# A change to a kernel

A Trainium2 kernel in raw Bass for eight cores. Each change is traced through the code before it is run; then its result is given, and at the end why.

## The inputs

From the reference program:

~~~python
kernel_name = 'mk_conv_preact_d1_conv_nhwc64_936563'
_drawn_inputs = setup_inputs
def setup_inputs(seed: int = 0):
    np.random.seed(seed)
    _w = jnp.asarray
    def _rec_inputs():
        import jax
        import jax.numpy as jnp
        _gk = jax.random.key(seed)
        x = -1.504e-05 + 0.9999 * jax.random.normal(jax.random.fold_in(_gk, 1), (1024, 64, 14, 64), jnp.float32)
        return x
    x = _rec_inputs()
    def _L0_conv_setup():
        import jax, jax.numpy as jnp
        import numpy as np
        EMB = 64
        SEQ = 14
        C = 64
        B = 1024
        LN_EPS = 1e-05
        key = jax.random.key(seed)
        ks = jax.random.split(key, 8)
        s = 1.0 / np.sqrt(EMB)
        return {'x': jax.random.normal(ks[0], (B, C, SEQ, EMB), dtype=jnp.float32), 'w_c': jax.random.normal(ks[1], (SEQ, SEQ), dtype=jnp.float32) * (1.0 / np.sqrt(SEQ)), 'Wq': jax.random.normal(ks[2], (EMB, EMB), dtype=jnp.float32) * s, 'bq': jax.random.normal(ks[3], (EMB,), dtype=jnp.float32) * 0.01, 'Wk': jax.random.normal(ks[4], (EMB, EMB), dtype=jnp.float32) * s, 'bk': jax.random.normal(ks[5], (EMB,), dtype=jnp.float32) * 0.01, 'Wv': jax.random.normal(ks[6], (EMB, EMB), dtype=jnp.float32) * s, 'bv': jax.random.normal(ks[7], (EMB,), dtype=jnp.float32) * 0.01, 'ln_g': jnp.ones((SEQ,), dtype=jnp.float32), 'ln_b': jnp.zeros((SEQ,), dtype=jnp.float32)}
    _L0_conv_all = _L0_conv_setup()
    _L0_conv_in = {k: v for k, v in _L0_conv_all.items() if k in ('w_c', 'Wq', 'bq', 'Wk', 'bk', 'Wv', 'bv', 'ln_g', 'ln_b', )}
    del _L0_conv_all
    return {
        "x": x,
        "L0_conv_w_c": _L0_conv_in["w_c"],
        "L0_conv_Wq": _L0_conv_in["Wq"],
        "L0_conv_bq": _L0_conv_in["bq"],
        "L0_conv_Wk": _L0_conv_in["Wk"],
        "L0_conv_bk": _L0_conv_in["bk"],
        "L0_conv_Wv": _L0_conv_in["Wv"],
        "L0_conv_bv": _L0_conv_in["bv"],
        "L0_conv_ln_g": _L0_conv_in["ln_g"],
        "L0_conv_ln_b": _L0_conv_in["ln_b"],
    }
def setup_inputs(seed=0):
    import zlib
    import numpy as np
    out = dict(_drawn_inputs(seed))
    spreads = {'L0_conv_ln_g': (1.0, 0.6), 'L0_conv_ln_b': (0.0, 2.0)}
    factors = {'L0_conv_bq': 57.636, 'L0_conv_bk': 64.0, 'L0_conv_bv': 5.651}
    for name, (base, spread) in spreads.items():
        noise = np.random.default_rng([zlib.crc32(name.encode()), seed]).standard_normal(out[name].shape)
        drawn = base * np.exp(spread * noise) if base else spread * noise
        out[name] = jnp.asarray(drawn.astype(out[name].dtype))
    for name, factor in factors.items():
        out[name] = (out[name] * factor).astype(out[name].dtype)
    return out
~~~

## The kernel

This version passes the check below.

~~~python
from contextlib import ExitStack
import numpy as np
import concourse.bass as bass
from concourse import mybir
F32 = mybir.dt.float32
ALU = mybir.AluOpType
ACT = mybir.ActivationFunctionType
AX_X = mybir.AxisListType.X
CORES = 8
P = 128
QUAD = 32
PAIR = 2
SETS = 2
SIDES = 2
UNIT = 2
SIDE_BLOCKS = 8
FOUR = 64
OWN, OTHER = 0, 1
X_SLOTS = 16
XS_SLOTS = 4
W_SLOTS = 4
RES_SLOTS = 4
B_SLOTS = 16
BD_SLOTS = 2
Z_LAG = 7
O_LAG = 8
STATS_LEAD = 5
GN_PAIRS = 2
GN_GROUP = 2
GN_EPS = 1e-5
LN_EPS = 1e-5
def conv_preact_kernel(nc, x_t, x_rows, consts, out_t, SEQ, EMB):
    NP, _, COLS = x_t.shape
    ROWS = PAIR * SEQ
    DATA = 2 * ROWS
    GROUPS = COLS // DATA
    HALF = GROUPS // 2 * DATA
    N = GROUPS
    BLOCKS = SIDE_BLOCKS
    NB = UNIT * N
    NU = NP // UNIT
    SCALE = float(EMB) ** -0.5
    assert NP % UNIT == 0 and NP % GN_PAIRS == 0 and UNIT == GN_PAIRS and GROUPS == 2 * BLOCKS
    TALL = QUAD * (SETS - 1) + ROWS
    assert SETS * EMB == P and ROWS <= QUAD and DATA <= FOUR and HALF <= 448 and UNIT * N * SEQ <= 448
    with ExitStack() as ctx:
        def sb(name, shape, dt=F32):
            return ctx.enter_context(nc.sbuf_tensor(name, shape, dt))
        def psum(name, shape):
            return ctx.enter_context(nc.psum_tensor(name, shape, F32))
        def sem(name):
            return ctx.enter_context(nc.semaphore(name))
        layout, width = const_layout(SEQ, EMB, NB)
        const = sb("const", [P, width])
        part = {name: const[0:rows, at:at + n] for name, (at, rows, n) in layout.items()}
        aw = sb("aw", [P, 2, EMB])
        a_bd = sb("a_bd", [P, P])
        w_col = sb("w_col", [P, 1])
        g_all = sb("g_all", [P, NB, SEQ])
        b_all = sb("b_all", [P, NB, SEQ])
        half_all = part["half"].rearrange("p (n s) -> p n s", s=PAIR)
        minus_half = sb("minus_half", [P, 2, GN_PAIRS])
        three = sb("three", [P, NB])
        ln_eps = sb("ln_eps", [P, 1])
        xt = sb("xt", [P, X_SLOTS, COLS])
        res = sb("res", [P, RES_SLOTS, 2 * HALF])
        xs = sb("xs", [P, XS_SLOTS, SETS, BLOCKS, EMB])
        a_wts = sb("a_wts", [P, W_SLOTS, EMB])
        v_wts = sb("v_wts", [P, W_SLOTS, EMB])
        zt = sb("zt", [P, 2, 2, HALF])
        hbd = sb("hbd", [P, 2, 2 * GROUPS, SETS, QUAD])
        stats = sb("stats", [P, 2, SIDES, 6])
        moments = sb("moments", [P, 2, GN_PAIRS, 2])
        gnsq = sb("gnsq", [P, 2, GN_PAIRS])
        gvar = sb("gvar", [P, 2, GN_PAIRS])
        gve = sb("gve", [P, 2, GN_PAIRS])
        gneg = sb("gneg", [P, 2, B_SLOTS])
        gscale = sb("gscale", [P, 2, B_SLOTS])
        gshift = sb("gshift", [P, B_SLOTS])
        h_bias = sb("h_bias", [P, B_SLOTS])
        o_bias = sb("o_bias", [P, B_SLOTS])
        en = sb("en", [P, 2, 2, UNIT, BLOCKS, PAIR, SEQ])
        esum = sb("esum", [P, NB])
        cent = sb("cent", [P, NB, SEQ])
        cg = sb("cg", [P, NB, SEQ])
        sq = sb("sq", [P, NB, SEQ])
        ssum = sb("ssum", [P, NB])
        lve = sb("lve", [P, NB])
        lln = sb("lln", [P, NB])
        lrs0 = sb("lrs0", [P, NB])
        nw = [sb(f"nw{n}", [P, NB]) for n in range(3)]
        lrs = sb("lrs", [P, NB])
        t1 = sb("t1", [P, NB, SEQ])
        t2 = sb("t2", [P, NB, SEQ])
        tmax = sb("tmax", [P, NB])
        t3 = sb("t3", [P, NB, SEQ])
        ex = sb("ex", [P, NB, SEQ])
        den = sb("den", [P, NB])
        rden = sb("rden", [P, NB])
        rden_s = sb("rden_s", [P, NB, PAIR])
        att = sb("att", [P, NB, QUAD])
        att_t = sb("att_t", [P, 2, 2, UNIT, BLOCKS, QUAD])
        att_bd = sb("att_bd", [P, BD_SLOTS, SETS, 2, UNIT, BLOCKS, QUAD])
        ps_h = psum("ps_h", [P, SIDES, 512])
        ps_z = psum("ps_z", [P, 2, 512])
        ps_e = psum("ps_e", [P, 512])
        ps_m = psum("ps_m", [P, 512])
        ps_o = psum("ps_o", [P, 2, 512])
        mixed = ps_m[:, 0:NB * SEQ].rearrange("p (n k) -> p n k", k=SEQ)
        at_small = NB * SEQ
        at_bias = at_small + 4 * GN_PAIRS
        group_moments = ps_m[:, at_small:at_bias].rearrange("p (o n t) -> p o n t", o=2, t=2)
        h_sums = ps_m[:, at_bias:at_bias + GN_PAIRS]
        o_sums = ps_m[:, at_bias + GN_PAIRS:at_bias + 2 * GN_PAIRS]
        const_loaded = sem("const_loaded")
        cleared = sem("cleared")
        scaled = sem("scaled")
        weights_mm = sem("weights_mm")
        weights_done = sem("weights_done")
        xt_loaded = [sem(f"xt_loaded{k}") for k in range(X_SLOTS)]
        stored = [sem(f"stored{k}") for k in range(RES_SLOTS)]
        att_moved = [sem(f"att_moved{k}") for k in range(BD_SLOTS)]
        bn_ready = sem("bn_ready")
        aggr_ready = sem("aggr_ready")
        square_ready = sem("square_ready")
        xs_loaded = [sem(f"xs_loaded{k}") for k in range(XS_SLOTS)]
        gm_mm = sem("gm_mm")
        gneg_ready = sem("gneg_ready")
        gnsq_ready = sem("gnsq_ready")
        gvar_ready = sem("gvar_ready")
        gve_ready = sem("gve_ready")
        gscale_ready = sem("gscale_ready")
        gshift_ready = sem("gshift_ready")
        a_wts_ready = sem("a_wts_ready")
        v_wts_ready = sem("v_wts_ready")
        bias_mm = sem("bias_mm")
        h_bias_ready = sem("h_bias_ready")
        o_bias_ready = sem("o_bias_ready")
        h_mm = sem("h_mm")
        z_mm = sem("z_mm")
        zt_ready = sem("zt_ready")
        hbd_ready = sem("hbd_ready")
        e_mm = sem("e_mm")
        en_ready = sem("en_ready")
        mix_mm = sem("mix_mm")
        esum_ready = sem("esum_ready")
        cent_ready = sem("cent_ready")
        cg_ready = sem("cg_ready")
        sq_ready = sem("sq_ready")
        ssum_ready = sem("ssum_ready")
        lve_ready = sem("lve_ready")
        lln_ready = sem("lln_ready")
        lrs0_ready = sem("lrs0_ready")
        nw_ready = sem("nw_ready")
        lrs_ready = sem("lrs_ready")
        t1_ready = sem("t1_ready")
        t2_ready = sem("t2_ready")
        tmax_ready = sem("tmax_ready")
        t3_ready = sem("t3_ready")
        ex_ready = sem("ex_ready")
        den_ready = sem("den_ready")
        rden_ready = sem("rden_ready")
        rdens_ready = sem("rdens_ready")
        att_ready = sem("att_ready")
        att_t_ready = sem("att_t_ready")
        o_mm = sem("o_mm")
        res_ready = sem("res_ready")
        DMA = 16
        CLEARED = 9
        WEIGHTS = 3 + SETS
        MOVES = 2 * SETS * 2
        block = ctx.enter_context(nc.Block())
        def after(eng, semaphore, value):
            if value > 0:
                eng.wait_ge(semaphore, value)
        def has(q):
            return 0 <= q < NP
        def unit(u):
            return 0 <= u < NU
        def fills(q, slots=X_SLOTS):
            return (q // slots + 1) * DMA
        def moves(u):
            return (u // BD_SLOTS + 1) * MOVES * DMA
        def groups(q):
            return q // GN_PAIRS + 1
        def columns(q, at=0, n=COLS):
            return xt[:, q % X_SLOTS, at:at + n]
        def batch(b):
            return slice(EMB * b, EMB * b + EMB)
        def other(b):
            return batch(SETS - 1 - b)
        STEPS = range(-STATS_LEAD, NP + O_LAG)
        @block.sync
        def _(sp):
            def load(q):
                sp.dma_start(columns(q), x_t[q]).then_inc(xt_loaded[q % X_SLOTS], DMA)
            def load_rows(q):
                k = q % XS_SLOTS
                after(sp, z_mm, q - XS_SLOTS + 1)
                for c in range(2):
                    sp.dma_start(xs[FOUR * c:FOUR * c + DATA, k].rearrange("p b i e -> p (b i e)"),
                                 x_rows[q, c]).then_inc(xs_loaded[k], DMA)
            def store(q):
                k = q % RES_SLOTS
                sp.wait_ge(res_ready, 2 * (q + 1))
                sp.dma_start(out_t[q], res[:, k]).then_inc(stored[k], DMA)
            def move_attention(u):
                k = u % BD_SLOTS
                sp.wait_ge(att_t_ready, u + 1)
                after(sp, z_mm, UNIT * (u - BD_SLOTS + 1))
                for c in range(2):
                    for b in range(SETS):
                        for j in range(2):
                            rows, to = FOUR * c + QUAD * b, FOUR * c + ROWS * j
                            sp.dma_start(att_bd[to:to + ROWS, k, b, j].rearrange("p u i w -> p (u i w)"),
                                         att_t[rows:rows + ROWS, u % 2, j].rearrange("p u i w -> p (u i w)")
                                         ).then_inc(att_moved[k], DMA)
            for q in range(X_SLOTS):
                load(q)
            for q in range(XS_SLOTS - 1):
                load_rows(q)
            for q in STEPS:
                o, u = q - O_LAG, (q - STATS_LEAD) // UNIT
                if q - Z_LAG + XS_SLOTS - 1 >= XS_SLOTS - 1 and has(q - Z_LAG + XS_SLOTS - 1):
                    load_rows(q - Z_LAG + XS_SLOTS - 1)
                if has(o):
                    store(o)
                    if has(o + X_SLOTS):
                        load(o + X_SLOTS)
                if q % UNIT == 1 and unit(u):
                    move_attention(u)
            for k in range(RES_SLOTS):
                sp.wait_ge(stored[k], len(range(k, NP, RES_SLOTS)) * DMA)
        @block.gpsimd
        def _(pool):
            nc.gpsimd.memset(minus_half[:], -0.5).then_inc(cleared, 1)
            nc.gpsimd.memset(three[:], 3.0).then_inc(cleared, 1)
            nc.gpsimd.memset(ln_eps[:], LN_EPS).then_inc(cleared, 1)
            nc.gpsimd.memset(att[:], 0.0).then_inc(cleared, 1)
            nc.gpsimd.memset(a_bd[:], 0.0).then_inc(cleared, 1)
            nc.gpsimd.memset(att_bd[:], 0.0).then_inc(cleared, 1)
            pool.wait_ge(cleared, CLEARED)
            def scaled_norm_weights():
                pool.wait_ge(const_loaded, DMA)
                nc.gpsimd.tensor_scalar(g_all[:], part["ln_g"].unsqueeze(1).to_broadcast([P, NB, SEQ]), SCALE / 2,
                                        None, ALU.mult).then_inc(scaled, 1)
                nc.gpsimd.tensor_scalar(b_all[:], part["ln_b"].unsqueeze(1).to_broadcast([P, NB, SEQ]), SCALE,
                                        None, ALU.mult).then_inc(scaled, 1)
                pool.wait_ge(scaled, 2)
            def group_scale(q):
                k = q % B_SLOTS
                pool.wait_ge(gvar_ready, groups(q))
                after(pool, gscale_ready, groups(q - GN_PAIRS))
                nc.gpsimd.tensor_scalar(gve[:], gvar[:], 0.0, GN_EPS, ALU.max, ALU.add).then_inc(gve_ready, 1)
                pool.wait_ge(gve_ready, groups(q))
                after(pool, o_bias_ready, groups(q - B_SLOTS))
                after(pool, v_wts_ready, q - B_SLOTS + GN_PAIRS)
                nc.gpsimd.tensor_tensor(gscale[:, :, k:k + GN_PAIRS], gve[:], minus_half[:],
                                        ALU.pow).then_inc(gscale_ready, 1)
                pool.wait_ge(gscale_ready, groups(q))
                nc.gpsimd.tensor_tensor(gshift[:, k:k + GN_PAIRS], gneg[:, OWN, k:k + GN_PAIRS],
                                        gscale[:, OWN, k:k + GN_PAIRS], ALU.mult).then_inc(gshift_ready, 1)
            def softmax_shift(u):
                pool.wait_ge(tmax_ready, u + 1)
                after(pool, ex_ready, u)
                nc.gpsimd.tensor_tensor(t3[:], t2[:], tmax[:].unsqueeze(2).to_broadcast([P, NB, SEQ]),
                                        ALU.subtract).then_inc(t3_ready, 1)
            def centred_times_weight(u):
                pool.wait_ge(cent_ready, u + 1)
                after(pool, t1_ready, u)
                nc.gpsimd.tensor_tensor(cg[:], cent[:], g_all[:], ALU.mult).then_inc(cg_ready, 1)
            def normalise_attention(u):
                pool.wait_ge(rden_ready, u + 1)
                nc.gpsimd.tensor_tensor(rden_s[:], rden[:].unsqueeze(2).to_broadcast([P, NB, PAIR]), half_all,
                                        ALU.mult).then_inc(rdens_ready, 1)
                pool.wait_ge(rdens_ready, u + 1)
                after(pool, att_t_ready, u)
                nc.gpsimd.tensor_tensor(
                    att[:, :, 0:ROWS].rearrange("p n (s k) -> p n s k", s=PAIR),
                    ex[:].unsqueeze(2).to_broadcast([P, NB, PAIR, SEQ]),
                    rden_s[:].unsqueeze(3).to_broadcast([P, NB, PAIR, SEQ]),
                    ALU.mult).then_inc(att_ready, 1)
            def layer_norm(u):
                pool.wait_ge(lrs0_ready, u + 1)
                pool.wait_ge(lve_ready, u + 1)
                nc.gpsimd.tensor_tensor(nw[0][:], lrs0[:], lrs0[:], ALU.mult).then_inc(nw_ready, 1)
                pool.wait_ge(nw_ready, 3 * u + 1)
                nc.gpsimd.tensor_tensor(nw[1][:], nw[0][:], lve[:], ALU.mult).then_inc(nw_ready, 1)
                pool.wait_ge(nw_ready, 3 * u + 2)
                nc.gpsimd.tensor_tensor(nw[2][:], three[:], nw[1][:], ALU.subtract).then_inc(nw_ready, 1)
                pool.wait_ge(nw_ready, 3 * u + 3)
                nc.gpsimd.tensor_tensor(lrs[:], nw[2][:], lrs0[:], ALU.mult).then_inc(lrs_ready, 1)
                pool.wait_ge(cg_ready, u + 1)
                pool.wait_ge(lrs_ready, u + 1)
                nc.gpsimd.tensor_tensor(t1[:], cg[:], lrs[:].unsqueeze(2).to_broadcast([P, NB, SEQ]),
                                        ALU.mult).then_inc(t1_ready, 1)
                pool.wait_ge(t1_ready, u + 1)
                after(pool, t3_ready, u)
                nc.gpsimd.tensor_tensor(t2[:], t1[:], b_all[:], ALU.add).then_inc(t2_ready, 1)
            for q in STEPS:
                u = q // UNIT - 1
                if q == -1:
                    scaled_norm_weights()
                if q % UNIT == 0:
                    if has(q + 2):
                        group_scale(q + 2)
                    if unit(u - 1):
                        softmax_shift(u - 1)
                    if unit(u):
                        centred_times_weight(u)
                else:
                    if unit(u - 1):
                        normalise_attention(u - 1)
                    if unit(u):
                        layer_norm(u)
        @block.scalar
        def _(act):
            act.dma_start(const[:], consts).then_inc(const_loaded, DMA)
            nc.scalar.preload_act_table_set("natural_log_exp_and_others")
            act.wait_ge(cleared, CLEARED)
            def energies_out(q):
                act.wait_ge(e_mm, q + 1)
                after(act, mix_mm, (q // UNIT - 2) + 1)
                nc.scalar.activation(en[:, q // UNIT % 2, :, q % UNIT].rearrange("p j i s k -> p j i (s k)"),
                                     ps_e[:, 0:HALF].rearrange("p (j i w) -> p j i w", j=2, w=ROWS),
                                     ACT.Copy).then_inc(en_ready, 1)
            def h_out(q):
                k = q % B_SLOTS
                act.wait_ge(h_mm, SETS * (q + 1))
                act.wait_ge(h_bias_ready, groups(q))
                after(act, e_mm, q - 1)
                for b in range(SETS):
                    nc.scalar.activation(
                        hbd[batch(b), q % 2, :, b, 0:ROWS].rearrange("p (y h) w -> p y h w", y=SIDES),
                        ps_h[batch(b), :, 0:HALF].rearrange("p y (h w) -> p y h w", w=ROWS),
                        ACT.Identity, bias=h_bias[batch(b), k:k + 1],
                        scale=gscale[batch(b), OWN, k:k + 1]).then_inc(hbd_ready, 1)
            def z_out(q):
                act.wait_ge(z_mm, q + 1)
                after(act, o_mm, SETS * (q - 1))
                nc.scalar.activation(zt[:, q % 2], ps_z[:, :, 0:HALF], ACT.Copy).then_inc(zt_ready, 1)
            def scaled_a(q):
                k = q % B_SLOTS
                act.wait_ge(gscale_ready, groups(q))
                if q == 0:
                    act.wait_ge(weights_done, WEIGHTS)
                after(act, h_mm, SETS * (q - W_SLOTS + 1))
                nc.scalar.activation(a_wts[:, q % W_SLOTS], aw[:, 0], ACT.Copy,
                                     scale=gscale[:, OWN, k:k + 1]).then_inc(a_wts_ready, 1)
            def scaled_v(q):
                k = q % B_SLOTS
                after(act, o_mm, SETS * (q - W_SLOTS + 1))
                nc.scalar.activation(v_wts[:, q % W_SLOTS], aw[:, 1], ACT.Copy,
                                     scale=gscale[:, OTHER, k:k + 1]).then_inc(v_wts_ready, 1)
            def mean_square(q):
                act.wait_ge(aggr_ready, q + 1)
                m, n = q // GN_PAIRS % 2, q % GN_PAIRS
                nc.scalar.activation(moments[:, m, n, 1:2], moments[:, m, n, 0:1], ACT.Identity,
                                     bias=moments[:, m, n, 1:2],
                                     scale=moments[:, m, n, 0:1]).then_inc(square_ready, 1)
            def squares(u):
                act.wait_ge(cent_ready, u + 1)
                after(act, ssum_ready, u)
                nc.scalar.activation(sq[:], cent[:], ACT.Square).then_inc(sq_ready, 1)
            def exponential(u):
                act.wait_ge(t3_ready, u + 1)
                after(act, att_ready, u)
                nc.scalar.activation(ex[:], t3[:], ACT.Exp).then_inc(ex_ready, 1)
            def first_rsqrt(u):
                act.wait_ge(ssum_ready, u + 1)
                nc.scalar.activation(lln[:], ssum[:], ACT.Ln, bias=ln_eps[:, 0:1],
                                     scale=1.0 / SEQ).then_inc(lln_ready, 1)
                after(act, nw_ready, 3 * u)
                nc.scalar.activation(lve[:], ssum[:], ACT.Identity, bias=ln_eps[:, 0:1],
                                     scale=1.0 / SEQ).then_inc(lve_ready, 1)
                act.wait_ge(lln_ready, u + 1)
                after(act, lrs_ready, u)
                nc.scalar.activation(lrs0[:], lln[:], ACT.Exp, scale=-0.5).then_inc(lrs0_ready, 1)
            for q in STEPS:
                u = q // UNIT - 1
                if has(q - 1):
                    energies_out(q - 1)
                if q % UNIT == 1 and unit(u):
                    first_rsqrt(u)
                if has(q - Z_LAG):
                    z_out(q - Z_LAG)
                if q % UNIT == 0 and unit(u - 1):
                    exponential(u - 1)
                if has(q + 2):
                    scaled_a(q + 2)
                if has(q - Z_LAG):
                    scaled_v(q - Z_LAG)
                if q % UNIT == 0 and unit(u):
                    squares(u)
                if has(q + 1):
                    h_out(q + 1)
                if has(q + STATS_LEAD):
                    mean_square(q + STATS_LEAD)
        @block.vector
        def _(dve):
            nc.vector.memset(hbd[:], 0.0).then_inc(cleared, 1)
            nc.vector.memset(ps_m[:], 0.0).then_inc(cleared, 1)
            nc.vector.memset(ps_e[:], 0.0).then_inc(cleared, 1)
            def statistics(q, j):
                k = q % X_SLOTS
                if j == 0:
                    dve.wait_ge(xt_loaded[k], fills(q))
                    after(dve, aggr_ready, q - 1)
                nc.vector.bn_stats(stats[:, q % 2, j], columns(q, HALF * j, HALF)).then_inc(bn_ready, 1)
            def channel_variance(q):
                dve.wait_ge(bn_ready, SIDES * (q + 1))
                after(dve, gm_mm, groups(q - 2 * GN_PAIRS))
                nc.vector.bn_aggr(moments[:, q // GN_PAIRS % 2, q % GN_PAIRS],
                                  stats[:, q % 2].rearrange("p j t -> p (j t)")).then_inc(aggr_ready, 1)
            def group_negated(q):
                k = q % B_SLOTS
                dve.wait_ge(gm_mm, groups(q))
                after(dve, gshift_ready, groups(q - B_SLOTS))
                nc.vector.tensor_scalar(gneg[:, :, k:k + GN_PAIRS], group_moments[:, :, :, 0], -1.0, None,
                                        ALU.mult).then_inc(gneg_ready, 1)
            def group_square(q):
                k = q % B_SLOTS
                dve.wait_ge(gneg_ready, groups(q))
                nc.vector.tensor_tensor(gnsq[:], group_moments[:, :, :, 0], gneg[:, :, k:k + GN_PAIRS],
                                        ALU.mult).then_inc(gnsq_ready, 1)
            def group_variance(q):
                dve.wait_ge(gnsq_ready, groups(q))
                after(dve, gve_ready, groups(q - GN_PAIRS))
                nc.vector.tensor_tensor(gvar[:], group_moments[:, :, :, 1], gnsq[:], ALU.add).then_inc(gvar_ready, 1)
            def biases(q):
                k = q % B_SLOTS
                dve.wait_ge(bias_mm, groups(q))
                if unit(q // UNIT - 2):
                    dve.wait_ge(mix_mm, q // UNIT - 1)
                dve.wait_ge(gscale_ready, groups(q))
                after(dve, hbd_ready, SETS * (q - B_SLOTS + GN_PAIRS))
                after(dve, res_ready, 2 * (q - B_SLOTS + GN_PAIRS))
                nc.vector.scalar_tensor_tensor(out=h_bias[:, k:k + GN_PAIRS], in0=h_sums, scalar=w_col[:, 0:1],
                                               in1=gscale[:, OWN, k:k + GN_PAIRS], op0=ALU.add,
                                               op1=ALU.mult).then_inc(h_bias_ready, 1)
                nc.vector.tensor_scalar(o_bias[:, k:k + GN_PAIRS], o_sums, part["bv"], None,
                                        ALU.add).then_inc(o_bias_ready, 1)
            def row_sums(u):
                dve.wait_ge(mix_mm, u + 1)
                nc.vector.reduce_sum(esum[:], mixed, AX_X).then_inc(esum_ready, 1)
            def centre(u):
                dve.wait_ge(esum_ready, u + 1)
                after(dve, cg_ready, u)
                after(dve, sq_ready, u)
                nc.vector.scalar_tensor_tensor(
                    out=cent[:], in0=esum[:].unsqueeze(2).to_broadcast([P, NB, SEQ]), scalar=-1.0 / SEQ,
                    in1=mixed, op0=ALU.mult, op1=ALU.add).then_inc(cent_ready, 1)
            def square_sums(u):
                dve.wait_ge(sq_ready, u + 1)
                after(dve, lrs0_ready, u)
                nc.vector.reduce_sum(ssum[:], sq[:], AX_X).then_inc(ssum_ready, 1)
            def maxima(u):
                dve.wait_ge(t2_ready, u + 1)
                nc.vector.reduce_max(tmax[:], t2[:], AX_X).then_inc(tmax_ready, 1)
            def denominators(u):
                dve.wait_ge(ex_ready, u + 1)
                nc.vector.reduce_sum(den[:], ex[:], AX_X).then_inc(den_ready, 1)
            def reciprocals(u):
                dve.wait_ge(den_ready, u + 1)
                after(dve, rdens_ready, u)
                nc.vector.reciprocal(rden[:], den[:]).then_inc(rden_ready, 1)
            def transpose_attention(u):
                dve.wait_ge(att_ready, u + 1)
                if unit(u - 2):
                    dve.wait_ge(att_moved[u % BD_SLOTS], moves(u - 2))
                nc.vector.transpose(att_t[:, u % 2].rearrange("p j u i c -> p (j u i c)"),
                                    att[:].rearrange("p n c -> p (n c)")).then_inc(att_t_ready, 1)
            def result(q):
                k = q % B_SLOTS
                dve.wait_ge(o_mm, SETS * (q + 1))
                after(dve, stored[q % RES_SLOTS], fills(q - RES_SLOTS, RES_SLOTS))
                for c in range(2):
                    nc.vector.scalar_tensor_tensor(
                        out=res[:, q % RES_SLOTS].rearrange("p (i c w) -> p i c w", c=2, w=DATA)[:, :, c],
                        in0=ps_o[:, c, 0:HALF].rearrange("p (i w) -> p i w", w=DATA), scalar=o_bias[:, k:k + 1],
                        in1=columns(q).rearrange("p (i c w) -> p i c w", c=2, w=DATA)[:, :, c],
                        op0=ALU.add, op1=ALU.add).then_inc(res_ready, 1)
            def product_of_weights():
                dve.wait_ge(const_loaded, DMA)
                dve.wait_ge(cleared, CLEARED)
                nc.vector.tensor_copy(aw[:, 1], part["wv"]).then_inc(weights_done, 1)
                dve.wait_ge(weights_mm, 2 * SETS)
                nc.vector.tensor_copy(aw[:, 0], ps_h[:, 0, 0:EMB]).then_inc(weights_done, 1)
                for b in range(SETS):
                    nc.vector.tensor_copy(a_bd[batch(b), batch(b)], ps_h[batch(b), 0, 0:EMB]).then_inc(weights_done, 1)
                nc.vector.tensor_copy(w_col[:], ps_h[:, 0, EMB:EMB + 1]).then_inc(weights_done, 1)
            for q in STEPS:
                u = q // UNIT - 1
                s = q + STATS_LEAD
                even = q % UNIT == 0
                if q == -4:
                    product_of_weights()
                if even and unit(u - 1):
                    maxima(u - 1)
                if not even and unit(u - 1):
                    denominators(u - 1)
                if has(s):
                    statistics(s, 0)
                if not even and unit(u - 1):
                    reciprocals(u - 1)
                if has(q - O_LAG) and has(s):
                    result(q - O_LAG)
                if has(s):
                    statistics(s, 1)
                if even:
                    if unit(u):
                        row_sums(u)
                    if has(s):
                        channel_variance(s)
                    if unit(u):
                        centre(u)
                    if has(q + 2):
                        biases(q + 2)
                    if unit(u):
                        square_sums(u)
                    if has(q - O_LAG) and not has(s):
                        result(q - O_LAG)
                else:
                    if has(q + 3):
                        group_negated(q + 3)
                    if has(s):
                        channel_variance(s)
                    if has(q + 3):
                        group_square(q + 3)
                    if unit(u - 1):
                        transpose_attention(u - 1)
                    if has(q + 3):
                        group_variance(q + 3)
                    if has(q - O_LAG) and not has(s):
                        result(q - O_LAG)
        @block.tensor
        def _(pe):
            pe.wait_ge(const_loaded, DMA)
            for b in range(SETS):
                nc.tensor.matmul(ps_h[batch(b), 0, 0:EMB], part["wq"], part["wk"],
                                 start=True, stop=True).then_inc(weights_mm, 1)
                nc.tensor.matmul(ps_h[batch(b), 0, EMB:EMB + 1], part["wk"], part["bq"],
                                 start=True, stop=True).then_inc(weights_mm, 1)
            pe.wait_ge(weights_done, WEIGHTS)
            pe.wait_ge(cleared, CLEARED)
            def attended(q):
                u = q // UNIT
                pe.wait_ge(att_moved[u % BD_SLOTS], moves(u))
                pe.wait_ge(xs_loaded[q % XS_SLOTS], 2 * fills(q, XS_SLOTS))
                after(pe, zt_ready, q)
                for i in range(BLOCKS):
                    for c in range(2):
                        for b in range(SETS):
                            rows = slice(FOUR * c, FOUR * c + DATA)
                            z = nc.tensor.matmul(ps_z[other(b), c, i * DATA:(i + 1) * DATA],
                                                 xs[rows, q % XS_SLOTS, b, i],
                                                 att_bd[rows, u % BD_SLOTS, b, :, q % UNIT, i, 0:ROWS],
                                                 start=True, stop=True)
                z.then_inc(z_mm, 1)
            def group_means(q):
                m = q // GN_PAIRS % 2
                pe.wait_ge(square_ready, q + GN_PAIRS)
                after(pe, gvar_ready, groups(q - GN_PAIRS))
                after(pe, o_bias_ready, groups(q - GN_PAIRS))
                after(pe, cent_ready, q // UNIT - 2)
                nc.tensor.matmul(group_moments[:, OWN], part["group"], moments[:, m], start=True, stop=True)
                nc.tensor.matmul(group_moments[:, OTHER], part["group_other"], moments[:, m], start=True,
                                 stop=True).then_inc(gm_mm, 1)
            def bias_products(q):
                k = q % B_SLOTS
                pe.wait_ge(gshift_ready, groups(q))
                nc.tensor.matmul(h_sums, a_bd[:], gshift[:, k:k + GN_PAIRS], start=True, stop=True)
                nc.tensor.matmul(o_sums, part["wv_bd"], gshift[:, k:k + GN_PAIRS], start=True,
                                 stop=True).then_inc(bias_mm, 1)
            def mixing(u):
                pe.wait_ge(en_ready, UNIT * (u + 1))
                after(pe, cent_ready, u)
                for s in range(PAIR):
                    m = nc.tensor.matmul(mixed, part[f"mix{s}"],
                                         en[:, u % 2, :, :, :, s].rearrange("p j u i k -> p (j u i) k"),
                                         start=s == 0, stop=s == PAIR - 1)
                m.then_inc(mix_mm, 1)
            def wait_for_h(q):
                pe.wait_ge(a_wts_ready, q + 1)
                pe.wait_ge(xt_loaded[q % X_SLOTS], fills(q))
                after(pe, hbd_ready, SETS * q)
            def wait_for_outputs(q):
                pe.wait_ge(v_wts_ready, q + 1)
                pe.wait_ge(zt_ready, q + 1)
                after(pe, res_ready, 2 * q)
            def h_columns(q, b, j):
                h = nc.tensor.matmul(ps_h[batch(b), j, 0:HALF], a_wts[batch(b), q % W_SLOTS],
                                     columns(q, HALF * j, HALF)[batch(b)], start=True, stop=True)
                if j == SIDES - 1:
                    h.then_inc(h_mm, 1)
            def outputs(q, b, c):
                o = nc.tensor.matmul(ps_o[batch(b), c, 0:HALF], v_wts[other(b), q % W_SLOTS],
                                     zt[other(b), q % 2, c], start=True, stop=True)
                if c == 1:
                    o.then_inc(o_mm, 1)
            def energies(q):
                pe.wait_ge(hbd_ready, SETS * (q + 1))
                after(pe, en_ready, q)
                for j in range(2):
                    for i in range(BLOCKS):
                        for c in range(2):
                            g, m = 2 * i + c, BLOCKS * j + i
                            e = nc.tensor.matmul(ps_e[FOUR * c:FOUR * c + TALL, m * ROWS:(m + 1) * ROWS],
                                                 hbd[:, q % 2, 2 * g + j].rearrange("p b w -> p (b w)")[:, 0:TALL],
                                                 columns(q, g * DATA + j * ROWS, ROWS), start=True, stop=True)
                e.then_inc(e_mm, 1)
            for q in STEPS:
                u = q // UNIT - 1
                if has(q - Z_LAG):
                    attended(q - Z_LAG)
                if has(q + 1):
                    wait_for_h(q + 1)
                if has(q - O_LAG):
                    wait_for_outputs(q - O_LAG)
                for j in range(SIDES):
                    for b in range(SETS):
                        if has(q + 1):
                            h_columns(q + 1, b, j)
                        if has(q - O_LAG):
                            outputs(q - O_LAG, b, j)
                if q % UNIT == 1 and has(q + 3):
                    group_means(q + 3)
                if q % UNIT == 0 and has(q + 2):
                    bias_products(q + 2)
                if q % UNIT == 0 and unit(u):
                    mixing(u)
                if has(q):
                    energies(q)
def const_layout(seq, emb, nb):
    widths = {"group": (P, P), "group_other": (P, P), "mix0": (P, P), "mix1": (P, P), "wv": (P, emb), "wv_bd": (P, P), "wq": (emb, emb),
              "wk": (emb, emb),
              "bq": (emb, 1), "bv": (P, 1), "ln_g": (P, seq), "ln_b": (P, seq), "half": (P, nb * PAIR)}
    at, layout = 0, {}
    for name, (rows, n) in widths.items():
        layout[name] = (at, rows, n)
        at += n
    return layout, at
def packed(w_c, Wq, bq, Wk, bk, Wv, bv, ln_g, ln_b, nb):
    seq, emb = w_c.shape[0], Wq.shape[0]
    layout, width = const_layout(seq, emb, nb)
    const = np.zeros((P, width), np.float32)
    def put(name, a):
        at, rows, n = layout[name]
        const[0:rows, at:at + n] = a
    row = np.arange(P)
    group = np.where(row[:, None] // GN_GROUP == row[None, :] // GN_GROUP, np.float32(1 / GN_GROUP), 0)
    put("group", group)
    put("group_other", np.roll(group, emb, 1))
    for s in range(PAIR):
        mix = np.zeros((P, P), np.float32)
        for r in range(P // QUAD):
            at = slice(QUAD * r + seq * s, QUAD * r + seq * (s + 1))
            mix[at, at] = w_c.T
        put(f"mix{s}", mix)
    put("wv", np.tile(Wv.T, (SETS, 1)))
    wv_bd = np.zeros((P, P), np.float32)
    for b in range(SETS):
        wv_bd[emb * b:emb * (b + 1), emb * b:emb * (b + 1)] = Wv.T
    put("wv_bd", wv_bd)
    put("wq", Wq)
    put("wk", Wk)
    put("bq", bq[:, None])
    put("bv", np.tile(bv, SETS)[:, None])
    put("ln_g", ln_g[None, :])
    put("ln_b", ln_b[None, :])
    half = np.stack([(row % QUAD) // seq == s for s in range(PAIR)], 1).astype(np.float32)
    put("half", np.tile(half, nb))
    return const
def kernel(x, L0_conv_w_c, L0_conv_Wq, L0_conv_bq, L0_conv_Wk, L0_conv_bk, L0_conv_Wv, L0_conv_bv,
           L0_conv_ln_g, L0_conv_ln_b):
    import concourse.bacc as bacc
    from concourse.bass_utils import run_bass_kernel_spmd
    B, C, SEQ, EMB = x.shape
    share = B // CORES
    pairs, slots = share // SETS, C // (SIDES * PAIR)
    data = 2 * PAIR * SEQ
    x = np.asarray(x).reshape(CORES, pairs, SETS, C, SEQ, EMB)
    consts = packed(*(np.asarray(a) for a in (
        L0_conv_w_c, L0_conv_Wq, L0_conv_bq, L0_conv_Wk, L0_conv_bk, L0_conv_Wv, L0_conv_bv,
        L0_conv_ln_g, L0_conv_ln_b)), UNIT * slots)
    cores = []
    for c in range(CORES):
        turned = x[c].transpose(0, 1, 4, 2, 3).reshape(pairs, SETS * EMB, C * SEQ)
        rows = x[c].reshape(pairs, SETS, SIDE_BLOCKS, 2, data, EMB).transpose(0, 3, 4, 1, 2, 5)
        cores.append({"in_x_t": np.ascontiguousarray(turned),
                      "in_x_rows": np.ascontiguousarray(rows).reshape(pairs, 2, data, -1), "in_consts": consts})
    nc = bacc.Bacc("TRN2", target_bir_lowering=False, num_devices=CORES)
    args = [nc.dram_tensor(name, a.shape, mybir.dt.from_np(a.dtype), kind="ExternalInput").ap()
            for name, a in cores[0].items()]
    args.append(nc.dram_tensor("out_t", (pairs, P, C * SEQ), F32, kind="ExternalOutput").ap())
    conv_preact_kernel(nc, *args, SEQ, EMB)
    r = run_bass_kernel_spmd(nc, cores, core_ids=list(range(CORES)))
    out = np.stack([r.results[c]["out_t"] for c in range(CORES)])
    return np.ascontiguousarray(
        out.reshape(CORES, pairs, SETS, EMB, C, SEQ).transpose(0, 1, 2, 4, 5, 3)).reshape(B, C, SEQ, EMB)
~~~

## The check

Each version is built for the chip and then run in the instruction-level simulator with its race detector on. The run must end, and the outputs must be finite and agree with the reference within bounds. A version can fail by a data race, a semaphore race, a deadlock, NaN or inf, wrong values, a read of memory that it has not written, or a refusal by the build. The simulator fills memory that was never written with NaN and refuses most reads of bytes that still belong to an earlier tile.

## Change 1, to the kernel above

~~~diff
--- before.py
+++ after.py
@@ -16,14 +16,14 @@
 SIDE_BLOCKS = 8
 FOUR = 64
 OWN, OTHER = 0, 1
-X_SLOTS = 16
+X_SLOTS = 18
 XS_SLOTS = 4
 W_SLOTS = 4
 RES_SLOTS = 4
 B_SLOTS = 16
-BD_SLOTS = 2
-Z_LAG = 7
-O_LAG = 8
+BD_SLOTS = 3
+Z_LAG = 8
+O_LAG = 9
 STATS_LEAD = 5
 GN_PAIRS = 2
 GN_GROUP = 2
~~~

### Trace

1. The diff, in order.
 - `X_SLOTS` 16→18: the `xt` tensor, the list `xt_loaded`, `fills`, `columns`, the preload loop, and `load(o + X_SLOTS)`.
 - `BD_SLOTS` 2→3: the `att_bd` tensor, the list `att_moved`, `moves`, and the waits in `move_attention`, `attended` and `transpose_attention`.
 - `Z_LAG` 7→8: `attended`, `z_out`, `scaled_v`, `load_rows`.
 - `O_LAG` 8→9: `outputs`, `result`, `store`, and the end of `STEPS`.

2. Sizes: NP = 1024/8/2 = 64, COLS = 896, GROUPS = 16, NB = 32, NU = 32. `xt` is 18·896·4 = 64512 bytes per partition, and `att_bd` is 3·8192 = 24576. The growth is 7168 + 8192 = 15360 bytes. The other large tensors are res 14336, xs 16384, hbd 16384, att_t 8192, zt 7168, en 7168, att 4096, const 3704 and the 1792-byte ones. The whole comes to about 188300 bytes. The Trainium skill's SBUF page gives about 208 KiB usable, so the space holds with over 20 KB left. Three more semaphores fit in the 256 on the core, of which some are reserved.

3. `xt` ring. The preload fills pairs 0..17. At step q the sync queue runs `store(q-9)`, then `load(q+9)` into the slot of q-9. At q = 9 that is pair 18 in slot 0, after `res_ready >= 2`. Is pair 0 still read? `energies(0)` ran at step 0, and `result(0)` counted both increments after a chain through z, the attention and e. `statistics(18, 0)` comes at step 13 and waits `fills(18)` = 32 on `xt_loaded[0]`. Producer and consumer agree.

4. `xs` ring. The condition is q-8+3 >= 3, so step 8 loads pair 3 and step q loads q-5, after `z_mm >= q-8`. At q = 9, pair 4 needs `z_mm >= 1`, met by `attended(0)` at tensor step 8. Its reader `attended(4)` is at step 12. This closes.

5. z and output lags. `z_out(q-8)` waits `o_mm >= 2·(q-9)`, that is, outputs through pair q-10, issued at tensor step q-1. `attended(q-8)` waits `zt_ready >= q-8`. `outputs(q-9)` waits `v_wts_ready >= q-8`, set by `scaled_v(q-9)` one step earlier. For the bias ring, `biases(q+2)` waits `res_ready >= 2·(q-12)`, while results through q-10 stand earlier on the vector queue. No cycle appears in these.

6. `att_bd` writer: `move_attention(u)` at odd q, u = (q-5)//2, slot u % 3, after `sp.wait_ge(att_t_ready, u + 1)` and `z_mm >= 2·(u-2)`. Each move adds MOVES·DMA = 8·16 = 128 to `att_moved[u % 3]`. Unit 0 is moved at step 5 to slot 0, unit 1 at 7 to slot 1, unit 2 at 9 to slot 2. Unit 3 returns to slot 0 after `z_mm >= 2`, so both readers of unit 0 are finished. `attended` waits `att_moved[u % BD_SLOTS]` for `moves(u)`: units 0, 1, 2 each want 128 and unit 3 wants 256 on slot 0. That side is consistent.

7. `att_t` has a different depth: it is indexed `u % 2`. Does its reuse wait still name the right semaphore? The lines are `if unit(u - 2):` and `dve.wait_ge(att_moved[u % BD_SLOTS], moves(u - 2))`. With two slots, u and u-2 shared a semaphore. With three they do not. Units 0 and 1 skip the wait. For u = 2 (vector step 9, where q//2 - 2 = 2) it is `att_moved[2] >= moves(0)` = (0//3 + 1)·128 = 128.

8. Who raises `att_moved[2]`? Only moves of units 2, 5, 8 and so on. The first, `move_attention(2)`, stands behind `att_t_ready >= 3`, and the third `att_t_ready` increment is `transpose_attention(2)` itself, which stands behind the wait in step 7. Could another increment fill it? Unit 5 comes later on the same sync queue, and units 0 and 1 raise `att_moved[0]` and `att_moved[1]`. The cycle is closed: vector waits for sync, sync waits for vector.

9. Does anything fail sooner? Up to vector step 9 only units 0 and 1 were transposed, into `att_t[:, 0]` and `att_t[:, 1]`, each once, and slots 0 and 1 of `att_bd` were written once after the `cleared` memset. The sync queue reaches step 9 because `store(0)` needs only `result(0)`, which precedes `transpose_attention` on the vector queue. No unordered pair shows up in that stretch.

10. Forecast: the vector queue stops in `transpose_attention(2)` and the sync queue in `move_attention(2)`, on every schedule. The rest starve behind them, and the run ends in a deadlock.

Verdict before the run: it deadlocks (chance of passing: 2 in 100).

### Result

The version deadlocked.

~~~text
DeadlockException: Deadlock detected!
simulate(): machine quiescent with 14 timeline(s) still parked — deadlock:
  Core 0: DVE waits for SP, SP waits for DVE.
  Core 0: DVE is stuck at I-3666 (StreamTranspose, kernel.py:471): att_moved2 (Sem129) is 0 and must be >= 128. SP I-103 (DMACopy, kernel.py:215) would add 16, but SP is stuck at it; 79 more instructions would add to it.
  Core 0: SP is stuck at I-103 (DMACopy, kernel.py:215): att_t_ready (Sem175) is 2 and must be >= 3. DVE I-3666 (StreamTranspose, kernel.py:471) would add 1, but DVE is stuck at it; 29 more instructions would add to it.
  Core 0: ACT is stuck at I-2067 (EventSemaphore, just before kernel.py:368): t3_ready (Sem169) is 3 and must be >= 4. PL I-908 (TensorTensor, kernel.py:266) would add 1, but comes 5 instructions after I-900, where PL is stuck; 28 more instructions would add to it.
  Core 0: PL is stuck at I-900 (EventSemaphore, just before kernel.py:254): gvar_ready (Sem140) is 6 and must be >= 7. DVE I-3669 (TensorTensor, kernel.py:429) would add 1, but comes 2 instructions after I-3666, where DVE is stuck; 25 more instructions would add to it.
  Core 0: PE is stuck at I-5800 (Matmult, kernel.py:572): gshift_ready (Sem143) is 6 and must be >= 7. PL I-905 (TensorTensor, kernel.py:261) would add 1, but comes 3 instructions after I-900, where PL is stuck; 25 more instruc
~~~

## Trying a fix

Steps 7 and 8 of the trace found this: DVE I-3666 waits for `att_moved2` at 128, while SP I-103 needs `att_t_ready` at 3, which I-3666 itself adds. The wait must index the semaphore by unit u - 2, whose count `moves(u - 2)` already gives.

~~~diff
--- before.py
+++ after.py
@@ -468,5 +468,5 @@
                 dve.wait_ge(att_ready, u + 1)
                 if unit(u - 2):
-                    dve.wait_ge(att_moved[u % BD_SLOTS], moves(u - 2))
+                    dve.wait_ge(att_moved[(u - 2) % BD_SLOTS], moves(u - 2))
                 nc.vector.transpose(att_t[:, u % 2].rearrange("p j u i c -> p (j u i c)"),
                                     att[:].rearrange("p n c -> p (n c)")).then_inc(att_t_ready, 1)
~~~

Unit 2 now waits for `att_moved[0]` at 128, which the move of unit 0 supplies at step 5. Unit 5 waits for `att_moved[0]`'s neighbour at index 0 too, at 256 from unit 3, so counts match. The next increment on a slot, from unit u + 1, needs `att_t_ready` at u + 2, after this wait. Space is unchanged. The remaining risk is a fault in the longer lags that the early stop hid; the rings recount cleanly. Chance of passing: 95 in 100.

The patched version passed the check.

The pass confirms that the mutual wait is gone and that no other fault shows with all four new values kept; the patched version was not run on a chip. The patch cures the fault and gives up no part of the change; no other wait in the printed code indexes `att_moved` by a unit other than the one it awaits. One correction to the forecast: "`att_moved[0]`'s neighbour at index 0" is `att_moved[0]` itself, which unit 5 awaits at 256.

## Why change 1 failed

The rule lies in the code: `att_t` has two slots, so its next writer must come after the moves of unit u-2 are complete, and a wait on `att_moved` for them must name the semaphore that those moves raised. Before the change `BD_SLOTS = 2` protected the line, since u and u-2 then gave one index. A chip, not run, would hang as well: the Trainium skill's page on debugging hangs lists an unsatisfiable set of semaphore waits as a cause.

The trace in hindsight. The forecast was right, and steps 7 and 8 decided it. Recounted, the eight moves of 16 per unit, the 15360 bytes of growth and the first blocked vector step 9 all hold. The result settles step 9's question about an earlier failure. The patched version, which changes one wait, supports the closings of steps 2 to 6 in the simulator; it shows nothing about a chip.

To carry over. When one ring's depth changes, check every wait that guards another buffer of a different depth through that ring's semaphores: the index must name the semaphore that the awaited unit raised, not the one the current unit will raise.
